# A change to a kernel

A Trainium2 kernel in raw Bass. Each change is traced through the code before it is run; then its result is given, and at the end why.

## The inputs

From the reference program:

~~~python
kernel_name = 'mk_early_fusion_d2_tok_img768_r4_2fb372'
~~~

The reference program's inputs, by name, type and shape:

~~~text
x: float32 [32, 96, 96, 3]
txt: float32 [32, 77, 192]
L0_tok_gamma: float32 [3840]
L0_tok_beta: float32 [3840]
L0_tok_W: float32 [3840, 192]
L0_tok_b: float32 [192]
L0_attn_w_qkv: float32 [576, 192]
L0_attn_w_proj: float32 [192, 192]
L0_attn_b_proj: float32 [192]
L0_ffn_v_w: float32 [192]
L0_ffn_v_b: float32 []
L0_ffn_gate_w: float32 [192, 8]
L0_ffn_gate_b: float32 [8]
L0_ffn_w1: float32 [8, 192, 768]
L0_ffn_b1: float32 [8, 768]
L0_ffn_w2: float32 [8, 768, 192]
L0_ffn_b2: float32 [8, 192]
L0_ffn_out_w: float32 [2, 192]
L0_ffn_out_b: float32 [192]
L0_ffn_bk_scale: float32 [192]
L1_attn_w_qkv: float32 [576, 192]
L1_attn_w_proj: float32 [192, 192]
L1_attn_b_proj: float32 [192]
L1_ffn_Wr: float32 [192, 8]
L1_ffn_W1: float32 [8, 192, 768]
L1_ffn_b1: float32 [8, 768]
L1_ffn_W2: float32 [8, 768, 192]
L1_ffn_b2: float32 [8, 192]
~~~

## The kernel

This version passes the check below. Parts that the changes do not touch are left out, as marked.

~~~python
from contextlib import ExitStack
import concourse.bass as bass
from concourse import mybir
F32 = mybir.dt.float32
F32R = mybir.dt.float32r
BF16 = mybir.dt.bfloat16
I32 = mybir.dt.int32
U32 = mybir.dt.uint32
ALU = mybir.AluOpType
ACT = mybir.ActivationFunctionType
AX = mybir.AxisListType
P = 128
S = 32
PATCH, CH, SHIFTS = 16, 3, 5
NPATCH = 36
NTXT = 77
T = NPATCH + NTXT
N = S * T
D = 192
HD = D // 2
HEADS, DH = 12, 16
G, R = 3, 4
E, F = 8, 768
FC = F // P
NF = PATCH * PATCH * SHIFTS * CH
NPIX = PATCH * PATCH * CH + 4 * PATCH * CH
KP = 120
NK = NPIX // KP
NTOK = S * NPATCH // P
TILES = 2 * N // P + E
ROW = 208
EPS_TOK, EPS = 1e-3, 1e-5
V_MAX, FEAT_MAX = 3.0, 10.0
UNUSED = 8192
C_EYE, C_TRI, C_ONE, C_IOTA, C_REV = 0, 128, 256, 384, 512
C_P1 = 640
C_IOT = C_P1 + 1
C_IOB = C_IOT + TILES
C_KEY = C_IOB + S
C_CEIL = C_KEY + E
NCEIL = N // P + 1
C_RST = C_CEIL + NCEIL
C_ALT = C_RST + E * S
C_NHALF = C_ALT + T
C_SEL = C_NHALF + S
C_END = C_SEL + S
FEAT_OPS = 13
CHAIN_PER_TILE = 2
CHAIN_TILES = (T - 1) // CHAIN_PER_TILE
class Idx:
    def __init__(self, m, c, U):
        self.m, self.c, self.U = m, c, U
    def __add__(self, o):
        return Idx(self.m, self.c + o, self.U)
    @property
    def val(self):
        return self.c if isinstance(self.m, int) and self.m == 0 else self.U * self.m + self.c
    @property
    def par(self):
        return self.c % self.U
    @property
    def turn(self):
        q = self.c // self.U
        return q if isinstance(self.m, int) and self.m == 0 else self.m + q
    def live(self, n):
        return not (isinstance(self.m, int) and self.m == 0) or 0 <= self.c < n
    def first(self, n):
        return isinstance(self.m, int) and self.m == 0 and self.c < n
def steps(eng, body, first, last, whole, U):
    lo = -(-whole[0] // U)
    hi = max(lo, (whole[1] + 1) // U)
    for k in range(first, lo * U):
        body(Idx(0, k, U))
    if hi > lo:
        with eng.Fori(lo, hi) as m:
            for u in range(U):
                body(Idx(m, u, U))
    for k in range(hi * U, last + 1):
        body(Idx(0, k, U))
def fusion_kernel(nc, ins, out):
    with ExitStack() as ctx:
        def sb(name, shape, dt=F32):
            return ctx.enter_context(nc.sbuf_tensor(name, shape, dt))
        def dram(name, shape, dt=F32):
            return nc.dram_tensor(name, shape, dt, kind="Internal").ap()
        sems = {}
        def sem(name):
            if name not in sems:
                sems[name] = ctx.enter_context(nc.semaphore(name))
            return sems[name]
# ... lines 91 to 93 left out
        feat_d = dram("feat_d", (3, N))
        ps = ctx.enter_context(nc.psum_tensor("ps", [P, 8, 512], F32))
        cst = sb("cst", [P, C_END])
        eye = cst[:, C_EYE:C_EYE + P]
        ones_bf = sb("ones_bf", [P, P], BF16)
        tri_bf = sb("tri_bf", [P, P], BF16)
        w1 = sb("w1", [HD + 1, 2, E * F])
        w2 = sb("w2", [P, E * FC, D])
        b2 = sb("b2", [P, E * D])
        wqh = sb("wqh", [HD, 2, 2 * G, P], F32R)
        wql = sb("wql", [HD, 2, 2 * G, P], F32R)
        wvh = sb("wvh", [HD, 2, D], F32R)
        wvl = sb("wvl", [HD, 2, D], F32R)
        wpr = sb("wpr", [HD, 2, D])
        wqr = sb("wqr", [HD, 2, 2 * G, P])
        wvr = sb("wvr", [HD, 2, D])
        bpr = sb("bpr", [T, D])
        wg = sb("wg", [HD + 1, 2, E + 1])
        lgt = sb("lgt", [T, S * (E + 1)])
        epst = sb("epst", [P, 2])
        def load(q, dst, src, s, n=16):
            q.dma_start(dst, src).then_inc(sem(s), n)
        UT = 3
        with ExitStack() as early:
            def tb(name, shape, dt=F32):
                return early.enter_context(nc.sbuf_tensor(name, shape, dt))
# ... lines 120 to 130 left out
            tokb = tb("tokb", [1, D])
            tbias = tb("tbias", [P, D])
        H = sb("H", [T, S * D])
        UA = 4
        bst = [sb(f"bst{i}", [T, 6]) for i in range(2)]
        bs2 = [sb(f"bs2{i}", [T, 6]) for i in range(2)]
        mv1 = [sb(f"mv1{i}", [T, 4]) for i in range(2)]
        mv2 = [sb(f"mv2{i}", [T, 4]) for i in range(2)]
        xn = [sb(f"xn{i}", [T, D]) for i in range(2)]
        xTh = [sb(f"xTh{i}", [HD, 2, 2, T], F32R) for i in range(2)]
        xTl = [sb(f"xTl{i}", [HD, 2, 2, T], F32R) for i in range(2)]
        hb = [sb(f"hb{i}", [T, D]) for i in range(2)]
        h2 = [sb(f"h2{i}", [T, D]) for i in range(UA)]
        x2 = [sb(f"x2{i}", [T, ROW]) for i in range(UA)]
        x2T = [sb(f"x2T{i}", [HD + 1, 2, T]) for i in range(2)]
        psc = sb("psc", [T, D])
        wprb = sb("wprb", [P, G, D], BF16)
        wraw = sb("wraw", [P, G, D])
        avec = sb("avec", [2 * S, T * 2])
        xy = sb("xy", [2 * S, T * 2])
# ... lines 151 to 156 left out
        with ExitStack() as mid:
            def ab(name, shape, dt=F32):
                return mid.enter_context(nc.sbuf_tensor(name, shape, dt))
            qT = [ab(f"qT{i}", [P, G, 2, T]) for i in range(2)]
            kT = [ab(f"kT{i}", [P, G, 2, T]) for i in range(2)]
            vv = [ab(f"vv{i}", [T, HEADS, 2 * DH]) for i in range(2)]
            avT = ab("avT", [P, G * T])
            mx = ab("mx", [T, HEADS])
            pr = ab("pr", [T, R, G, T])
            pT = ab("pT", [T, G, R, T])
            rs = ab("rs", [T, HEADS])
            on = ab("on", [T, HEADS, DH])
            oT = ab("oT", [HD, 2, T])
        with ExitStack() as mid:
# ... lines 171 to 184 left out
            CK = 8
# ... lines 186 to 196 left out
        with ExitStack() as mid:
            UM = 4
# ... lines 199 to 230 left out
        def seen(eng, name, L, count):
            eng.wait_ge(sem(name), count + left[name] if L else count)
        def at(tile, i, n, width=None):
            return tile[:, bass.ds(i.val * n, width or n)]
        nhalf = cst[:, C_NHALF:C_NHALF + 1]
        block = ctx.enter_context(nc.Block())
        TOK = dict(first=-2, last=NTOK - 1, whole=(UT, NTOK - 1 - 2), U=UT)
# ... lines 238 to 246 left out
            def step(k):
                i = k + 5
                if i.c >= UT and i.live(NTOK):
                    e.wait_ge(sem("tk_cen"), i.val - 2)
                    load(e, pix[i.par][:, :], ins["pixels"][bass.ds(i.val * P, P), :], f"pix_in{i.par}")
                i = k
                if i.live(NTOK):
                    e.wait_ge(sem("tk_out"), i.val + 1)
                    load(e, tok_d[bass.ds(i.val * P, P), :], tout[i.par][:, :], f"tok_st{i.par}")
# ... lines 256 to 261 left out
            def step(k):
                i = k + 2
                if i.live(NTOK):
                    mu = tmu[i.par]
                    e.wait_ge(sem("tk_var"), i.val + 1)
                    e.tensor_tensor(mu[:, 2:3], mu[:, 1:2], epst[:, 0:1], ALU.add).then_inc(sem("tk_rs"), 1)
                    e.wait_ge(sem("tk_rs"), 2 * i.val + 1)
                    e.tensor_tensor(mu[:, 3:4], mu[:, 2:3], nhalf, ALU.pow).then_inc(sem("tk_rs"), 1)
            steps(e, step, **TOK)
        def tok_vector(e):
            e.wait_ge(sem("consts"), 16)
            e.tensor_copy(ones_bf[:, :], cst[:, C_ONE:C_ONE + P]).then_inc(sem("masks"), 1)
            e.tensor_copy(tri_bf[:, :], cst[:, C_TRI:C_TRI + P]).then_inc(sem("masks"), 1)
            def weights():
                e.wait_ge(sem("gam_in"), 32)
# ... lines 277 to 291 left out
            def centre(i):
                mu = tmu[i.par]
                e.wait_ge(sem(f"pix_in{i.par}"), 16 * (i.turn + 1))
                if not i.first(UT):
                    e.wait_ge(sem("tk_T"), i.val - 2)
                e.tensor_tensor_reduce(cen[i.par][:, :], pix[i.par][:, :], mult[:, :], 1.0 / NF, 0.0,
                                       ALU.mult, ALU.add, mu[:, 0:1]).then_inc(sem("tk_mu"), 1)
                e.wait_ge(sem("tk_mu"), i.val + 1)
                e.tensor_scalar(cen[i.par][:, :], pix[i.par][:, :], mu[:, 0:1], None,
                                ALU.subtract).then_inc(sem("tk_cen"), 1)
            def step(k):
                i = k + 2
                if i.live(NTOK):
                    if i.first(1):
                        e.wait_ge(sem("mult_in"), 16)
                    centre(i)
                i = k + 1
                if i.live(NTOK):
                    e.wait_ge(sem("tk_T"), i.val + 1)
                    if not i.first(2):
                        e.wait_ge(sem("tk_mm"), i.val - 1)
                    e.tensor_copy(zT[i.par][:, NK // 2:, :],
                                  ps[0:KP, 2 * i.par + 1, :].rearrange("p (k t) -> p k t", t=P)
                                  ).then_inc(sem("tk_zd"), 1)
                i = k + 2
                if i.live(NTOK):
                    e.wait_ge(sem("tk_sq"), i.val + 1)
                    e.tensor_tensor_reduce(sq[:, :], sq[:, :], mult[:, :], 1.0 / NF, 0.0,
                                           ALU.mult, ALU.add, tmu[i.par][:, 1:2]).then_inc(sem("tk_var"), 1)
                i = k
                if i.live(NTOK):
                    if i.first(1):
                        weights()
                        e.wait_ge(sem("tbias"), 1)
                    e.wait_ge(sem("tk_mm"), i.val + 1)
                    e.wait_ge(sem("tk_rs"), 2 * i.val + 2)
                    if not i.first(UT):
                        e.wait_ge(sem(f"tok_st{i.par}"), 16 * i.turn)
                    e.scalar_tensor_tensor(out=tout[i.par][:, :], in0=ps[:, 6, 0:D], scalar=tmu[i.par][:, 3:4],
                                           in1=tbias[:, :], op0=ALU.mult, op1=ALU.add).then_inc(sem("tk_out"), 1)
            steps(e, step, **TOK)
        def tok_scalar(e):
            def step(k):
                i = k + 2
                if i.live(NTOK):
                    e.wait_ge(sem("tk_cen"), i.val + 1)
                    if not i.first(1):
                        e.wait_ge(sem("tk_var"), i.val)
                    e.activation(sq[:, :], cen[i.par][:, :], ACT.Square).then_inc(sem("tk_sq"), 1)
                i = k + 1
                if i.live(NTOK):
                    e.wait_ge(sem("tk_T"), i.val + 1)
                    if not i.first(2):
                        e.wait_ge(sem("tk_mm"), i.val - 1)
                    e.copy(zT[i.par][:, 0:NK // 2, :],
                           ps[0:KP, 2 * i.par, :].rearrange("p (k t) -> p k t", t=P)).then_inc(sem("tk_za"), 1)
            steps(e, step, **TOK)
        def tok_tensor(e):
            e.wait_ge(sem("consts"), 16)
            def beta():
                e.wait_ge(sem("gam_in"), 32)
                for s in range(SHIFTS):
                    e.wait_ge(sem(f"wsh_in{s}"), 16)
                    for k in range(NK):
                        mm = e.matmul(ps[0:1, 7, 0:D], gam[:, 1, s, k:k + 1], wsh[:, s, k, :],
                                      start=(s == 0 and k == 0), stop=(s == SHIFTS - 1 and k == NK - 1))
                mm.then_inc(sem("beta_w"), 1)
                e.wait_ge(sem("brow"), 1)
                e.matmul(ps[:, 7, 0:D], cst[0:1, C_ONE:C_ONE + P], brow[:, :],
                         start=True, stop=True).then_inc(sem("beta_b"), 1)
            def step(k):
                i = k + 1
                if i.live(NTOK):
                    e.wait_ge(sem("tk_cen"), i.val + 1)
                    if not i.first(2):
                        e.wait_ge(sem("tk_za"), i.val - 1)
                        e.wait_ge(sem("tk_zd"), i.val - 1)
                    for c in range(NK):
                        mm = e.transpose(ps[0:KP, 2 * i.par + c // 4, (c % 4) * P:(c % 4 + 1) * P],
                                         cen[i.par][:, c * KP:(c + 1) * KP], eye)
                    mm.then_inc(sem("tk_T"), 1)
                i = k
                if i.live(NTOK):
                    if i.first(1):
                        beta()
                        e.wait_ge(sem("weff"), SHIFTS * NK)
                    else:
                        e.wait_ge(sem("tk_out"), i.val)
                    e.wait_ge(sem("tk_za"), i.val + 1)
                    e.wait_ge(sem("tk_zd"), i.val + 1)
                    for c in range(NK):
                        mm = e.matmul(ps[:, 6, 0:D], zT[i.par][:, c, :], weff[:, c, :],
                                      start=(c == 0), stop=(c == NK - 1))
                    mm.then_inc(sem("tk_mm"), 1)
            steps(e, step, **TOK)
        ATT = dict(first=-6, last=S, whole=(4, S - 7), U=UA)
        def att_sync(e, L):
# ... lines 389 to 401 left out
            else:
# ... lines 403 to 405 left out
                load(e, wqr[:, :, :, :], ins["wqk1"], "w_in1")
                load(e, wvr[:, :, :], ins["wv1"], "w_in1")
                load(e, wraw[:, :, :], ins["wpr1"], "w_in1")
                load(e, bpr[:, :], ins["bpr1"], "w_in1")
# ... lines 410 to 419 left out
            def step(k):
                i = k
                if i.live(S):
                    seen(e, "a_h2", L, i.val + 1)
                    load(e, acc_d[L][bass.ds(i.val * T, T), :], h2[i.par][:, :], f"st_h{i.par}")
                i = k + -1
                if i.live(S):
                    seen(e, "a_x2", L, i.val + 1)
                    load(e, rows_d[L][bass.ds(i.val * T, T), :], x2[i.par][:, :], f"st_x{i.par}")
            steps(e, step, **ATT)
        def att_pool(e, L):
            if L == 0:
                e.wait_ge(sem("tk_out"), NTOK)
                e.wait_ge(sem("tk_mm"), NTOK)
                for q in range(UT):
                    e.wait_ge(sem(f"tok_st{q}"), 16 * (NTOK // UT))
                for p in range(UA):
                    e.memset(x2[p][:, D:ROW], 0.0).then_inc(sem("x2_set"), 1)
                for p in range(2):
                    e.memset(vv[p][:, :, :], 1.0).then_inc(sem("v_set"), 1)
                e.wait_ge(sem("x2_set"), UA)
                for p in range(UA):
                    e.memset(x2[p][:, D:D + 1], 1.0).then_inc(sem("x2_set"), 1)
            else:
                e.wait_ge(sem("sp_mm"), S // 2)
                for p in range(2):
                    e.memset(vb[p][:, :, :], 0.0).then_inc(sem("vb_set"), 1)
            e.wait_ge(sem(f"w_in{L}"), 80)
            def rstd(m, mv, i):
                seen(e, m, L, i.val + 1)
                e.tensor_tensor(mv[0:T, 2:3], mv[0:T, 1:2], epst[0:T, 1:2], ALU.add).then_inc(sem(m + "r"), 1)
                seen(e, m + "r", L, 2 * i.val + 1)
                e.tensor_tensor(mv[0:T, 3:4], mv[0:T, 2:3], nhalf[0:T], ALU.pow).then_inc(sem(m + "r"), 1)
            def step(k):
                i = k + 1
                if i.live(S):
                    seen(e, "a_ln", L, i.val + 1)
                    if not i.first(2):
                        seen(e, "a_h2", L, i.val - 1)
                    e.tensor_tensor(hb[i.par % 2][:, :], at(H, i, D), bpr[:, :], ALU.add).then_inc(sem("a_hb"), 1)
                i = k
                if i.live(S):
                    rstd("a_nv", mv2[i.par % 2], i)
                i = k + 6
                if i.live(S):
                    rstd("a_mv", mv1[i.par % 2], i)
            steps(e, step, **ATT)
        def part_view(b):
            return (ps[:, 4, 0:4 * T] if b == 4 else ps[:, 5, 0:2 * T]).rearrange("p (g i t) -> p g i t", i=2, t=T)
        def qk_tile(L, j):
            if L == 0:
                return (qT, kT)[j.c % 2][j.c // 2 % 2]
            return (qTb, kTb)[j.c % 2][j.c // 2 % 2]
        def att_vector(e, L):
            if L == 0:
                e.wait_ge(sem("x2_set"), 2 * UA)
                e.wait_ge(sem("v_set"), 2)
                e.wait_ge(sem("wh"), 2)
                e.tensor_tensor(wql[:, :, :, :], wqr[:, :, :, :], wqh[:, :, :, :], ALU.subtract).then_inc(sem("wl"), 1)
                e.tensor_tensor(wvl[:, :, :], wvr[:, :, :], wvh[:, :, :], ALU.subtract).then_inc(sem("wl"), 1)
            else:
                prepare_vector(e)
            e.wait_ge(sem(f"h_in{L}"), 32 if L == 0 else 16)
            def step(k):
                i = k + -1
                if i.live(S):
                    mv = mv2[i.par % 2]
# ... lines 487 to 490 left out
                    e.tensor_scalar(x2[i.par][:, 0:D], h2[i.par][:, :], mv[:, 0:1], mv[:, 3:4],
                                    ALU.subtract, ALU.mult).then_inc(sem("a_x2"), 1)
                i = k + 5
                if i.live(S):
# ... lines 495 to 498 left out
                    e.tensor_scalar(xn[i.par % 2][:, :], at(H, i, D), mv[:, 0:1], mv[:, 3:4],
                                    ALU.subtract, ALU.mult).then_inc(sem("a_ln"), 1)
                i = k + 6
                if i.live(S):
                    e.bn_stats(bst[i.par % 2][:, :], at(H, i, D)).then_inc(sem("a_bs"), 1)
                i = k + 1
                if i.live(S) and L == 0:
# ... lines 506 to 512 left out
                    e.tensor_tensor(pr[:, :, :, :], sc, mx3.unsqueeze(3).broadcast_to([T, R, G, T]),
                                    ALU.subtract).then_inc(sem("a_sub"), 1)
                if i.live(S) and L == 1:
                    seen(e, "a_s", L, i.val + 1)
# ... lines 517 to 523 left out
                if i.live(S):
# ... lines 525 to 528 left out
                    if L == 0:
                        e.tensor_copy(vv[i.par % 2][:, :, 0:DH], src).then_inc(sem("a_vc"), 1)
                    else:
                        e.tensor_scalar(vb[i.par % 2][:, :, 0:DH], src, 0.0, 0.5,
                                        ALU.is_ge, ALU.subtract).then_inc(sem("a_vc"), 1)
                i = k + 6
                if i.live(S):
                    e.bn_aggr(mv1[i.par % 2][:, 0:2], bst[i.par % 2][:, :]).then_inc(sem("a_mv"), 1)
                j = k + 3
                if j.live(S) and L == 1:
# ... lines 539 to 541 left out
                    for b, gs in ((4, slice(0, 2)), (5, slice(2, 3))):
                        e.tensor_scalar(qk_tile(L, j)[:, gs, :, :], part_view(b), 0.0, 0.5,
                                        ALU.is_ge, ALU.subtract).then_inc(sem("a_qc"), 1)
                i = k
                if i.live(S) and L == 0:
                    av = ps[0:T, 6, 0:G * P].rearrange("n (h d) -> n h d", h=HEADS)
                    seen(e, "a_aT", L, i.val + 1)
                    e.reciprocal(rs[:, :], av[:, :, DH]).then_inc(sem("a_rc"), 1)
                    seen(e, "a_rc", L, i.val + 1)
                    if not i.first(1):
                        seen(e, "a_oT", L, i.val)
                    e.tensor_tensor(on[:, :, :], av[:, :, 0:DH], rs[:, :].unsqueeze(2).broadcast_to([T, HEADS, DH]),
                                    ALU.mult).then_inc(sem("a_on"), 1)
                i = k + 1
                if i.live(S) and L == 0:
                    seen(e, "a_pt", L, i.val + 1)
                    if not i.first(1):
                        seen(e, "a_av", L, i.val)
                    e.tensor_copy(pT[:, 2, :, :], ps[0:T, 2, 0:R * T].rearrange("m (r n) -> m r n", r=R)
                                  ).then_inc(sem("a_pd"), 1)
                i = k + 5
                if i.live(S):
                    seen(e, "a_xc", L, i.val + 1)
                    pb = i.c // 2 % 2
                    e.tensor_tensor(xTl[pb][:, :, i.c % 2, :], ps[0:HD, 4, 0:2 * T].rearrange("p (c t) -> p c t", c=2),
                                    xTh[pb][:, :, i.c % 2, :], ALU.subtract).then_inc(sem("a_xl"), 1)
                i = k
                if i.live(S):
                    seen(e, "a_pj", L, i.val + 1)
                    seen(e, "a_hb", L, i.val + 1)
                    if not i.first(UA):
                        seen(e, f"st_h{i.par}", L, 16 * i.turn)
                    y = ps[0:T, 5, 0:D]
                    if L == 1:
                        e.tensor_tensor(ypr[:, :], y, psc[:, :], ALU.mult).then_inc(sem("a_yp"), 1)
# ... lines 577 to 590 left out
        def att_scalar(e, L):
            if L == 0:
                e.wait_ge(sem("w_in0"), 80)
                e.copy(wqh[:, :, :, :], wqr[:, :, :, :]).then_inc(sem("wh"), 1)
                e.copy(wvh[:, :, :], wvr[:, :, :]).then_inc(sem("wh"), 1)
            else:
                prepare_scalar(e)
            def step(k):
                i = k
                if i.live(S):
                    seen(e, "a_av", L, i.val + 1)
                    if L == 0:
                        if not i.first(1):
                            seen(e, "a_aT", L, i.val)
                        e.copy(avT[:, :], ps[:, 6, 0:G * T]).then_inc(sem("a_ac"), 1)
                    else:
                        if not i.first(1):
                            seen(e, "a_pj", L, i.val)
                        e.copy(oTb[:, :, :], ps[:, 6, 0:G * T].rearrange("p (g t) -> p g t", g=G)
                               ).then_inc(sem("a_oc"), 1)
                i = k + 1
                if i.live(S) and L == 0:
                    seen(e, "a_sub", L, i.val + 1)
                    e.activation(pr[:, :, :, :], pr[:, :, :, :], ACT.Exp).then_inc(sem("a_e"), 1)
                j = k + 3
                if j.live(S) and L == 0:
                    seen(e, "a_qm", L, j.val + 1)
                    if not j.first(UA):
                        seen(e, "a_s", L, j.val - 2)
                    scale = 1.0 if j.c % 2 else DH ** -0.5
                    for b, gs in ((4, slice(0, 2)), (5, slice(2, 3))):
                        e.mul(qk_tile(L, j)[:, gs, :, :], part_view(b), scale).then_inc(sem("a_qc"), 1)
                i = k + -1
                if i.live(S):
                    seen(e, "a_x2T", L, i.val + 1)
                    if not i.first(2):
                        seen(e, "a_g", L, i.val - 1)
                    src = ps[:, 7, 0:2 * T].rearrange("p (c t) -> p c t", c=2)
                    e.copy(x2T[i.par % 2][0:HD, 0, :], src[0:HD, 0, :]).then_inc(sem("a_x2c"), 1)
                    e.copy(x2T[i.par % 2][:, 1, :], src[0:HD + 1, 1, :]).then_inc(sem("a_x2c"), 1)
                i = k + 1
                if i.live(S) and L == 0:
                    seen(e, "a_pt", L, i.val + 1)
                    if not i.first(1):
                        seen(e, "a_av", L, i.val)
                    e.copy(pT[:, 0:2, :, :], ps[0:T, 0:2, 0:R * T].rearrange("m g (r n) -> m g r n", r=R)
                           ).then_inc(sem("a_pa"), 1)
                i = k + 5
                if i.live(S):
                    seen(e, "a_xT", L, i.val + 1)
                    if not i.first(UA):
                        seen(e, "a_v", L, i.val - 2)
                    e.copy(xTh[i.c // 2 % 2][:, :, i.c % 2, :], ps[0:HD, 4, 0:2 * T].rearrange("p (c t) -> p c t", c=2)
                           ).then_inc(sem("a_xc"), 1)
                i = k
                if i.live(S) and L == 0:
                    seen(e, "a_oT", L, i.val + 1)
                    if not i.first(1):
                        seen(e, "a_pj", L, i.val)
                    e.copy(oT[:, :, :], ps[0:HD, 6, 0:2 * T].rearrange("p (c t) -> p c t", c=2)).then_inc(sem("a_oc"), 1)
            steps(e, step, **ATT)
        def att_tensor(e, L):
            if L == 0:
                e.wait_ge(sem("wl"), 2)
            else:
                prepare_tensor(e)
                e.wait_ge(sem("signs"), 5)
            e.wait_ge(sem(f"w_in{L}"), 80)
            passes = ((0, 0), (0, 1), (1, 0)) if L == 0 else ((0, 0), (0, 1))
            wq_, wv_, x_ = (wqh, wql), (wvh, wvl), (xTh, xTl)
            def step(k):
                i = k + 1
                if i.live(S):
                    seen(e, "a_qc", L, 2 * (i.val + 2 - i.c % 2))
                    if not i.first(1):
                        if L == 0:
                            seen(e, "a_pa", L, i.val)
                            seen(e, "a_pd", L, i.val)
                        else:
                            seen(e, "a_sub", L, i.val)
                    pb, u = i.c // 2 % 2, i.c % 2
                    q_, k_ = (qT[pb], kT[pb]) if L == 0 else (kTb[pb], qTb[pb])
                    for g in range(G):
                        for r in range(R):
                            mm = e.matmul(ps[0:T, r, g * T:(g + 1) * T], q_[32 * r:32 * r + DH, g, u, :],
                                          k_[32 * r:32 * r + DH, g, u, :], start=True, stop=True)
                    mm.then_inc(sem("a_s"), 1)
                i = k
                if i.live(S):
                    seen(e, "a_vc", L, i.val + 1)
                    if not i.first(1):
                        seen(e, "a_oc", L, i.val)
                    if L == 0:
                        seen(e, "a_pa", L, i.val + 1)
                        seen(e, "a_pd", L, i.val + 1)
                    else:
                        seen(e, "a_sub", L, i.val + 1)
                    for g in range(G):
                        for r in range(R):
                            v_ = vv[i.par % 2] if L == 0 else vb[i.par % 2]
                            w_ = pT[:, g, r, :] if L == 0 else binq[:, r, g, :]
                            mm = e.matmul(ps[32 * r:32 * r + 32, 6, g * T:(g + 1) * T], v_[:, R * g + r, :], w_,
                                          start=True, stop=True)
                    mm.then_inc(sem("a_av"), 1)
                i = k + 2
                if i.live(S):
                    seen(e, "a_xl", L, i.val + 1)
                    if (k + -2).live(S):
                        seen(e, "a_gc", L, k.val - 1)
# ... lines 700 to 773 left out
                if i.live(S):
# ... lines 775 to 777 left out
                    if L == 0:
                        for c in range(2):
                            mm = e.matmul(ps[0:T, 5, 0:D], oT[:, c, :], wpr[:, c, :], start=(c == 0), stop=(c == 1))
                    else:
                        for g in range(G):
                            mm = e.matmul(ps[0:T, 5, 0:D], oTb[:, g, :], wprb[:, g, :],
                                          start=(g == 0), stop=(g == G - 1))
                    mm.then_inc(sem("a_pj"), 1)
            steps(e, step, **ATT)
        def prepare_scalar(e):
            e.wait_ge(sem("w_in1"), 80)
            e.activation(waq[:, :, :], wqr[:, :, :, :].rearrange("p c j o -> p c (j o)"), ACT.Abs).then_inc(sem("wabs"), 1)
            e.activation(wav[:, :, :], wvr[:, :, :], ACT.Abs).then_inc(sem("wabs"), 1)
            e.activation(wap[:, :, :], wraw[:, :, :], ACT.Abs).then_inc(sem("wabs"), 1)
        def prepare_tensor(e):
            half_w = G * P
            e.wait_ge(sem("wabs"), 3)
            for b in range(2):
                for c in range(2):
                    e.matmul(ps[0:HD, b, 0:half_w], cst[0:HD, C_ONE:C_ONE + HD],
                             waq[:, c, b * half_w:(b + 1) * half_w], start=(c == 0), stop=(c == 1))
            for c in range(2):
                e.matmul(ps[0:HD, 2, 0:D], cst[0:HD, C_ONE:C_ONE + HD], wav[:, c, :], start=(c == 0), stop=(c == 1))
            for g in range(G):
                mm = e.matmul(ps[0:T, 3, 0:D], cst[:, C_ONE:C_ONE + T], wap[:, g, :], start=(g == 0), stop=(g == G - 1))
            mm.then_inc(sem("abs_sum"), 1)
            e.wait_ge(sem("chain"), 4 * (T - 1) + 3)
            e.matmul(ps[0:S, 6, 0:2 * T], cst[0:2 * S, C_SEL:C_SEL + S], xy[:, :], start=True,
                     stop=True).then_inc(sem("chain_b"), 1)
            e.wait_ge(sem("feat_in"), 16)
            e.wait_ge(sem("spg"), 1)
            for i in range(S):
                if i % 2 == 0 and i >= 4:
                    e.wait_ge(sem("sp_add"), i // 2 - 1)
                mm = e.matmul(ps[0:T, 4 + i // 2 % 2, (i % 2) * D:(i % 2 + 1) * D], fT[:, i * T:(i + 1) * T],
                              spg[:, :], start=True, stop=True)
                if i % 2:
                    mm.then_inc(sem("sp_mm"), 1)
        def prepare_vector(e):
            seq = [0]
            def chained(ins_):
                seq[0] += 1
                ins_.then_inc(sem("feats"), 1)
                e.wait_ge(sem("feats"), seq[0])
            fw = xy[0:S, :].rearrange("s (t c) -> s t c", c=2)
            av = avec[0:S, :].rearrange("s (t c) -> s t c", c=2)
            bw = ps[0:S, 6, 0:2 * T].rearrange("s (t c) -> s t c", c=2)
            alt = cst[0:S, C_ALT:C_ALT + T]
            e.wait_ge(sem("chain_b"), 1)
            f = [feat[:, j, :] for j in range(8)]
            chained(e.tensor_tensor(f[0], fw[:, :, 0], bw[:, ::-1, 0], ALU.add))
            chained(e.tensor_tensor(f[0], f[0], av[:, :, 0], ALU.subtract))
            chained(e.tensor_tensor(f[0], f[0], alt, ALU.mult))
            chained(e.tensor_tensor(f[1], fw[:, :, 1], bw[:, ::-1, 1], ALU.add))
            chained(e.tensor_tensor(f[1], f[1], av[:, :, 1], ALU.subtract))
            chained(e.tensor_tensor(f[2], f[0], f[0], ALU.mult))
            chained(e.tensor_tensor(f[3], f[1], f[1], ALU.mult))
# ... lines 835 to 837 left out
            chained(e.scalar_tensor_tensor(out=f[6], in0=f[1], scalar=-1.0, in1=f[4], op0=ALU.mult, op1=ALU.mult))
            chained(e.tensor_scalar(feat[:, 5:7, :], feat[:, 5:7, :], FEAT_MAX, -FEAT_MAX, ALU.min, ALU.max))
            e.memset(f[7], 1.0).then_inc(sem("feats"), 1)
            e.wait_ge(sem("abs_sum"), 1)
            e.tensor_scalar(wqr[:, :, :, :], wqr[:, :, :, :], 0.0, 0.5, ALU.is_ge, ALU.subtract).then_inc(sem("signs0"), 1)
            e.tensor_scalar(wvr[:, :, :], wvr[:, :, :], 0.0, 0.5, ALU.is_ge, ALU.subtract).then_inc(sem("signs0"), 1)
            e.wait_ge(sem("signs0"), 2)
            for c in range(2):
                two = lambda w: w[:, c, :, :].rearrange("p (b j) o -> p b (j o)", b=2)
                e.scalar_tensor_tensor(out=two(wqh), in0=ps[0:HD, 0:2, 0:G * P], scalar=0.0, in1=two(wqr),
                                       op0=ALU.is_gt, op1=ALU.mult).then_inc(sem("signs"), 1)
                e.scalar_tensor_tensor(out=wvh[:, c, :], in0=ps[0:HD, 2, 0:D], scalar=0.0, in1=wvr[:, c, :],
                                       op0=ALU.is_gt, op1=ALU.mult).then_inc(sem("signs"), 1)
            e.tensor_scalar(wprb[:, :, :], wraw[:, :, :], 0.0, 0.5, ALU.is_ge, ALU.subtract).then_inc(sem("signs"), 1)
            e.tensor_scalar(psc[:, :], ps[0:T, 3, 0:D], 4.0 / D, None, ALU.mult).then_inc(sem("psc"), 1)
            e.wait_ge(sem("sp_in"), 32)
            e.tensor_tensor(spg[:, :], spw[:, :], bks[:, :], ALU.mult).then_inc(sem("spg"), 1)
            e.wait_ge(sem("h_in1"), 16)
            for j in range(S // 2):
                hj = H[:, 2 * j * D:2 * (j + 1) * D]
                e.wait_ge(sem("sp_mm"), j + 1)
# ... lines 859 to 862 left out
        KB = 2 * S
        def route_vector(e, L):
            seq = [0]
            def chained(ins_):
                seq[0] += 1
                ins_.then_inc(sem(f"r_dve{L}"), 1)
                e.wait_ge(sem(f"r_dve{L}"), seq[0])
            def bc(x, axis, shape):
                return x.unsqueeze(axis).broadcast_to(shape)
            TSE, TES = [T, S, E], [T, E, S]
            seen(e, "a_gc", L, S)
            lg = lgt[:, :].rearrange("t (s e) -> t s e", e=E + 1)
            keys = bc(cst[0:T, C_KEY:C_KEY + E], 1, TSE)
            if L == 0:
                chained(e.tensor_scalar(vcol[:, :], lg[:, :, E], V_MAX, -V_MAX, ALU.min, ALU.max))
# ... lines 878 to 887 left out
            chained(e.tensor_tensor(msk[:, :, :].rearrange("t e s -> t s e"), sel[0][:, :, :], sel[1][:, :, :], ALU.add))
            e.tensor_tensor(wts[:, 0, :], top[1][:, :], top[0][:, :], ALU.subtract).then_inc(sem("r_gap"), 1)
            seen(e, "r_cnt", L, 1)
            within = ps[0:T, 0, 0:E * S]
# ... lines 892 to 948 left out
        def route_tensor(e, L):
# ... lines 950 to 952 left out
            e.matmul(ps[0:T, 0, 0:E * S], tri_bf[0:T, 0:T], m, start=True, stop=True)
            e.matmul(ps[0:T, 1, 0:E * S], ones_bf[0:T, 0:T], m, start=True, stop=True).then_inc(sem("r_cnt"), 1)
            if L == 0:
                e.matmul(ps[0:S, 6, 0:T], vcol[:, :], eye[0:T, 0:T], start=True, stop=True)
                e.matmul(ps[S:2 * S, 6, 0:T], vcol[:, :], cst[0:T, C_REV:C_REV + T], start=True,
                         stop=True).then_inc(sem("vrow"), 1)
            for c in range(KB // CK):
                seen(e, "r_l", L, c + 1)
# ... lines 961 to 967 left out
        def route_scalar(e, L):
            seen(e, "r_gap", L, 1)
            e.activation(wts[:, 1, :], wts[:, 0, :], ACT.Exp).then_inc(sem("r_exp"), 1)
        def route_sync(e, L):
            for p in range(UA):
                seen(e, f"st_x{p}", L, 16 * (S // UA))
            e.wait_ge(sem(f"r_dve{L}"), ROUTE_COMB[L])
            load(e, rows_d[L].rearrange("(s t) c -> t s c", t=T)[:, :, D + 1:D + 1 + E], comb[:, :, :], f"comb{L}")
        EXP = dict(first=-2, last=TILES - 1, whole=(4, TILES - 1 - 4), U=UM)
# ... lines 977 to 982 left out
            def copy_index(cur_, table, count, i):
                e.tensor_copy(cur_[i.par][:, :], at(table, i, 1)).then_inc(sem(count), 1)
            def gather(i):
                e.indirect_dma_start(out=xg[i.par][:, :], out_offset=None, in_=rows_d[L],
                                     in_offset=bass.IndirectOffsetOnAxis(ap=gcur[i.par][:, :], axis=0),
                                     bounds_check=bound, oob_is_err=False).then_inc(sem(f"m_g{i.par}"), 16)
# ... lines 989 to 996 left out
            def step(k):
                i = k
                seen(e, "m_si", L, i.val + 1)
                seen(e, "m_yw", L, i.val + 1)
                if not i.first(1):
                    seen(e, "m_sc", L, 16 * i.val)
                if (k + 1).live(TILES):
                    copy_index(scur, sidx, "m_si", k + 1)
                e.indirect_dma_start(out=acc_d[L], out_offset=bass.IndirectOffsetOnAxis(ap=scur[i.par][:, :], axis=0),
                                     in_=yw[i.par][:, :], in_offset=None, bounds_check=bound, oob_is_err=False,
                                     compute_op=ALU.add).then_inc(sem("m_sc"), 16)
                i = k + UM
                if i.live(TILES):
                    seen(e, "m_gi", L, i.val + 1)
                    seen(e, "m_xT", L, k.val + 1)
                    if (i + 1).live(TILES):
                        seen(e, f"m_g{(k + 1).par}", L, 16 * ((k + 1).turn + 1))
                        copy_index(gcur, gidx, "m_gi", i + 1)
                    gather(i)
            steps(e, step, first=0, last=TILES - 1, whole=(4, TILES - 1 - 5), U=UM)
            seen(e, "m_sc", L, 16 * TILES)
        def expert_of(e, i):
            return e.value_load(eti[0:1, bass.ds(i.val, 1)], min_val=0, max_val=E - 1)
# ... lines 1020 to 1022 left out
            def step(k):
                i = k
                if i.live(TILES):
                    seen(e, "m_act", L, 2 * i.val + 2)
                    for c in range(FC):
                        mm = e.transpose(ps[:, 2 + c // 3, (c % 3) * P:(c % 3 + 1) * P], hact[:, c * P:(c + 1) * P], eye)
                    mm.then_inc(sem("m_hT"), 1)
                i = k + 2
                if i.live(TILES):
                    seen(e, f"m_g{i.par}", L, 16 * (i.turn + 1))
                    if not i.first(1):
                        seen(e, "m_xc", L, 2 * i.val)
                    e.transpose(ps[0:HD, 5, 0:P], xg[i.par][:, 0:HD], eye)
                    e.transpose(ps[0:HD + 1, 5, P:2 * P], xg[i.par][:, HD:D + 1], eye).then_inc(sem("m_xT"), 1)
                i = k + 1
                if i.live(TILES):
                    ex = expert_of(e, i)
                    seen(e, "m_xc", L, 2 * i.val + 2)
                    for b in range(2):
                        for c in range(2):
                            kk = HD + c
                            w = w1[0:kk, c, bass.ds(ex * F + b * (F // 2), F // 2)]
                            mm = e.matmul(ps[:, b, 0:F // 2], xgT[i.par][0:kk, c, :], w, start=(c == 0), stop=(c == 1))
                        mm.then_inc(sem("m_up"), 1)
                i = k
                if i.live(TILES):
                    ex = expert_of(e, i)
                    seen(e, "m_hc", L, i.val + 1)
                    seen(e, "m_hd", L, i.val + 1)
                    if not i.first(1):
                        seen(e, "m_y", L, i.val)
                    w2f = w2[:, :, :].rearrange("p c d -> p (c d)")
                    for c in range(FC):
                        mm = e.matmul(ps[:, 4, 0:D], hTs[:, c, :], w2f[:, bass.ds(ex * (FC * D) + c * D, D)],
                                      start=(c == 0), stop=(c == FC - 1))
                    mm.then_inc(sem("m_dn"), 1)
            steps(e, step, **EXP)
        def exp_scalar(e, L):
            func = ACT.Gelu_apprx_tanh if L == 0 else ACT.Relu
            def step(k):
                i = k
                if i.live(TILES):
                    seen(e, "m_hT", L, i.val + 1)
                    if not i.first(1):
                        seen(e, "m_dn", L, i.val)
                    e.copy(hTs[:, 0:3, :], ps[:, 2, 0:3 * P].rearrange("p (c t) -> p c t", c=3)).then_inc(sem("m_hc"), 1)
                i = k + 2
                if i.live(TILES):
                    seen(e, "m_xT", L, i.val + 1)
                    if not i.first(UM):
                        seen(e, "m_up", L, 2 * (i.val - 3))
                    src = ps[:, 5, 0:2 * P].rearrange("p (c t) -> p c t", c=2)
                    e.copy(xgT[i.par][0:HD, 0, :], src[0:HD, 0, :]).then_inc(sem("m_xc"), 1)
                    e.copy(xgT[i.par][:, 1, :], src[0:HD + 1, 1, :]).then_inc(sem("m_xc"), 1)
                i = k + 1
                if i.live(TILES):
                    for b in range(2):
                        seen(e, "m_up", L, 2 * i.val + b + 1)
                        if b == 0 and not i.first(1):
                            seen(e, "m_hT", L, i.val)
                        e.activation(hact[:, b * (F // 2):(b + 1) * (F // 2)], ps[:, b, 0:F // 2], func
                                     ).then_inc(sem("m_act"), 1)
# ... lines 1085 to 1111 left out
            def step(k, with_chain):
                i = k
                seen(e, "m_hT", L, i.val + 1)
                if not i.first(1):
                    seen(e, "m_dn", L, i.val)
                e.tensor_copy(hTs[:, 3:, :], ps[:, 3, 0:3 * P].rearrange("p (c t) -> p c t", c=3)).then_inc(sem("m_hd"), 1)
                if with_chain:
                    chain(k, 0)
                    chain(k, 1)
                ex = expert_of(e, i)
                seen(e, "m_dn", L, i.val + 1)
                e.tensor_tensor(yb[:, :], ps[:, 4, 0:D], b2[:, bass.ds(ex * D, D)], ALU.add).then_inc(sem("m_y"), 1)
                seen(e, "m_y", L, i.val + 1)
                if not i.first(UM):
                    seen(e, "m_sc", L, 16 * (i.val - 3))
                e.tensor_scalar(yw[i.par][:, :], yb[:, :], xg[i.par][:, bass.ds(ex + (D + 1), 1)], None,
                                ALU.mult).then_inc(sem("m_yw"), 1)
# ... lines 1129 to 1135 left out
        ROUTE_COMB, ROUTE_ALL = {}, {}
        @block.vector
        def _(e):
            tok_vector(e)
            for L in range(2):
                att_vector(e, L)
                ROUTE_ALL[L] = route_vector(e, L)
                ROUTE_COMB[L] = ROUTE_ALL[L] - 6
                exp_vector(e, L)
        @block.scalar
        def _(e):
            tok_scalar(e)
            for L in range(2):
                att_scalar(e, L)
                route_scalar(e, L)
                exp_scalar(e, L)
        @block.tensor
        def _(e):
            tok_tensor(e)
            for L in range(2):
                att_tensor(e, L)
                route_tensor(e, L)
                exp_tensor(e, L)
        @block.gpsimd
        def _(e):
            tok_pool(e)
            for L in range(2):
                att_pool(e, L)
                exp_pool(e, L)
        @block.sync
        def _(e):
            tok_sync(e)
            for L in range(2):
                att_sync(e, L)
                route_sync(e, L)
def _constants():
# ... lines 1172 to 1184 left out
    c[:, C_RST:C_RST + E * S] = np.tile(np.arange(S) > 0, E)
# ... lines 1186 to 1189 left out
def _rim(a, fill=0):
    import numpy as np
    q = PATCH
    lead = a.shape[:-3]
    parts = (a[..., 1:q + 1, 1:q + 1, :], a[..., 0, 1:q + 1, :], a[..., q + 1, 1:q + 1, :],
             a[..., 1:q + 1, 0, :], a[..., 1:q + 1, q + 1, :])
    return np.concatenate([x.reshape(*lead, -1) for x in parts], axis=-1)
def _layout(a):
# ... lines 1198 to 1207 left out
    def spread(v):
        v = v.reshape(q, q, SHIFTS, CH, -1)
        r = np.zeros((SHIFTS, v.shape[-1], q + 2, q + 2, CH), v.dtype)
        for s, (di, dj) in enumerate(off):
            r[s, :, 1 + di:1 + di + q, 1 + dj:1 + dj + q] = v[:, :, s].transpose(3, 0, 1, 2)
        return _rim(r).transpose(0, 2, 1)
# ... lines 1214 to 1217 left out
    one = np.ones((q * q * SHIFTS * CH, 1), np.int64)
    m = spread(one)[..., 0]
    out["mult"] = np.tile((m > 0).sum(0).astype(np.float32)[None], (P, 1))
    out["L0_tok_b"] = a["L0_tok_b"]
    out["txt"] = a["txt"]
    halves = lambda w: np.ascontiguousarray(w.reshape(2, HD, -1).transpose(1, 0, 2))
    for L in range(2):
        w = a[f"L{L}_attn_w_qkv"].reshape(3, G, R, DH, D)
        pad = z(2, G, R, 32, D)
        pad[:, :, :, :DH] = w[:2]
        out[f"wqk{L}"] = halves(pad.reshape(2 * G * P, D).T).reshape(HD, 2, 2 * G, P)
        out[f"wv{L}"] = halves(w[2].reshape(D, D).T)
        wp = a[f"L{L}_attn_w_proj"].T
        if L == 0:
            out["wpr0"] = halves(wp)
        else:
            pad = z(G, R, 32, D)
            pad[:, :, :DH] = wp.reshape(G, R, DH, D)
            out["wpr1"] = np.ascontiguousarray(pad.reshape(G, P, D).transpose(1, 0, 2))
        out[f"bpr{L}"] = np.tile(a[f"L{L}_attn_b_proj"][None], (T, 1))
        g = z(D + 2, E + 1)
        if L == 0:
# ... lines 1240 to 1242 left out
            g[D, E] = a["L0_ffn_v_b"]
        else:
            g[:D, :E] = a["L1_ffn_Wr"]
        wg = z(HD + 1, 2, E + 1)
        wg[:HD, 0], wg[:, 1] = g[:HD], g[HD:D + 1]
        out[f"wg{L}"] = wg
        u1, c1, u2, c2 = [a[f"L0_ffn_{k}" if L == 0 else f"L1_ffn_{k}"] for k in
                          (("w1", "b1", "w2", "b2") if L == 0 else ("W1", "b1", "W2", "b2"))]
        wu = z(HD + 1, 2, E, F)
        wu[:HD] = u1.reshape(E, 2, HD, F).transpose(2, 1, 0, 3)
# ... lines 1253 to 1255 left out
        out[f"b2_{L}"] = np.tile(c2.reshape(1, E * D), (P, 1))
    out["spec_w"] = np.concatenate([a["L0_ffn_out_w"], a["L0_ffn_out_b"][None]], 0)
    out["spec_s"] = np.tile(a["L0_ffn_bk_scale"][None], (3, 1))
    return {k: np.ascontiguousarray(v) for k, v in out.items()}
def kernel(**inputs):
# ... lines 1261 to 1266 left out
    for name, v in laid.items():
        arrays[f"in_{name}"] = v
        aps[name] = nc.dram_tensor(f"in_{name}", v.shape, mybir.dt.from_np(v.dtype), kind="ExternalInput").ap()
    out = nc.dram_tensor("out", (S, T, D), F32, kind="ExternalOutput").ap()
# ... lines 1271 to 1274 left out
~~~

## The check

Each version is built for the chip and then run in the instruction-level simulator with its race detector on. The run must end, and the outputs must be finite and agree with the reference within bounds. A version can fail by a data race, a semaphore race, a deadlock, NaN or inf, wrong values, a read of memory that it has not written, or a refusal by the build. The simulator fills memory that was never written with NaN and refuses most reads of bytes that still belong to an earlier tile. The race detector takes semaphore waits and drains, with what follows from them, as order. Queue order serves between TensorE's matmuls and transposes, except in the row-tile case below; on another engine it does not order a compute instruction's write after an earlier compute instruction's read, whatever the distance. It also counts as data races, when nothing orders them, two engines on one PSUM bank and 32-partition quadrant, reads included; two matmuls from different row tiles of one tiling mode into one bank and quadrant; and two Pool instructions in which different Q7 cores both read or both write the same 16 partitions, the cores being counted from each operand's start partition. A wait on an engine's compute instruction covers its earlier compute instructions. Most reads of SBUF or PSUM bytes last written under another tensor's name are refused, padding included.

## Change 1, to the kernel above

~~~diff
--- before.py
+++ after.py
@@ -100,13 +100,13 @@
         w1 = sb("w1", [HD + 1, 2, E * F])
         w2 = sb("w2", [P, E * FC, D])
         b2 = sb("b2", [P, E * D])
-        wqh = sb("wqh", [HD, 2, 2 * G, P], F32R)
-        wql = sb("wql", [HD, 2, 2 * G, P], F32R)
-        wvh = sb("wvh", [HD, 2, D], F32R)
-        wvl = sb("wvl", [HD, 2, D], F32R)
+        wqh = sb("wqh", [P, 2, 2 * G, P], F32R)
+        wql = sb("wql", [P, 2, 2 * G, P], F32R)
+        wvh = sb("wvh", [P, 2, D], F32R)
+        wvl = sb("wvl", [P, 2, D], F32R)
         wpr = sb("wpr", [HD, 2, D])
-        wqr = sb("wqr", [HD, 2, 2 * G, P])
-        wvr = sb("wvr", [HD, 2, D])
+        wqr = sb("wqr", [P, 2, 2 * G, P])
+        wvr = sb("wvr", [P, 2, D])
         bpr = sb("bpr", [T, D])
         wg = sb("wg", [HD + 1, 2, E + 1])
         lgt = sb("lgt", [T, S * (E + 1)])
@@ -137,8 +137,8 @@
         mv1 = [sb(f"mv1{i}", [T, 4]) for i in range(2)]
         mv2 = [sb(f"mv2{i}", [T, 4]) for i in range(2)]
         xn = [sb(f"xn{i}", [T, D]) for i in range(2)]
-        xTh = [sb(f"xTh{i}", [HD, 2, 2, T], F32R) for i in range(2)]
-        xTl = [sb(f"xTl{i}", [HD, 2, 2, T], F32R) for i in range(2)]
+        xTh = [sb(f"xTh{i}", [P, 2, 2, T], F32R) for i in range(2)]
+        xTl = [sb(f"xTl{i}", [P, 2, 2, T], F32R) for i in range(2)]
         hb = [sb(f"hb{i}", [T, D]) for i in range(2)]
         h2 = [sb(f"h2{i}", [T, D]) for i in range(UA)]
         x2 = [sb(f"x2{i}", [T, ROW]) for i in range(UA)]
@@ -474,6 +474,9 @@
             if L == 0:
                 e.wait_ge(sem("x2_set"), 2 * UA)
                 e.wait_ge(sem("v_set"), 2)
+                for p in range(2):
+                    e.memset(xTh[p][HD:P, :, :, :].bitcast(F32), 0.0).then_inc(sem("xz"), 1)
+                    e.memset(xTl[p][HD:P, :, :, :].bitcast(F32), 0.0).then_inc(sem("xz"), 1)
                 e.wait_ge(sem("wh"), 2)
                 e.tensor_tensor(wql[:, :, :, :], wqr[:, :, :, :], wqh[:, :, :, :], ALU.subtract).then_inc(sem("wl"), 1)
                 e.tensor_tensor(wvl[:, :, :], wvr[:, :, :], wvh[:, :, :], ALU.subtract).then_inc(sem("wl"), 1)
@@ -563,8 +566,8 @@
                 if i.live(S):
                     seen(e, "a_xc", L, i.val + 1)
                     pb = i.c // 2 % 2
-                    e.tensor_tensor(xTl[pb][:, :, i.c % 2, :], ps[0:HD, 4, 0:2 * T].rearrange("p (c t) -> p c t", c=2),
-                                    xTh[pb][:, :, i.c % 2, :], ALU.subtract).then_inc(sem("a_xl"), 1)
+                    e.tensor_tensor(xTl[pb][0:HD, :, i.c % 2, :], ps[0:HD, 4, 0:2 * T].rearrange("p (c t) -> p c t", c=2),
+                                    xTh[pb][0:HD, :, i.c % 2, :], ALU.subtract).then_inc(sem("a_xl"), 1)
                 i = k
                 if i.live(S):
                     seen(e, "a_pj", L, i.val + 1)
@@ -640,7 +643,7 @@
                     seen(e, "a_xT", L, i.val + 1)
                     if not i.first(UA):
                         seen(e, "a_v", L, i.val - 2)
-                    e.copy(xTh[i.c // 2 % 2][:, :, i.c % 2, :], ps[0:HD, 4, 0:2 * T].rearrange("p (c t) -> p c t", c=2)
+                    e.copy(xTh[i.c // 2 % 2][0:HD, :, i.c % 2, :], ps[0:HD, 4, 0:2 * T].rearrange("p (c t) -> p c t", c=2)
                            ).then_inc(sem("a_xc"), 1)
                 i = k
                 if i.live(S) and L == 0:
@@ -652,10 +655,12 @@
         def att_tensor(e, L):
             if L == 0:
                 e.wait_ge(sem("wl"), 2)
+                e.wait_ge(sem("xz"), 4)
             else:
                 prepare_tensor(e)
                 e.wait_ge(sem("signs"), 5)
             e.wait_ge(sem(f"w_in{L}"), 80)
+            dh = 32 if L == 0 else DH
             passes = ((0, 0), (0, 1), (1, 0)) if L == 0 else ((0, 0), (0, 1))
             wq_, wv_, x_ = (wqh, wql), (wvh, wvl), (xTh, xTl)
             def step(k):
@@ -672,8 +677,8 @@
                     q_, k_ = (qT[pb], kT[pb]) if L == 0 else (kTb[pb], qTb[pb])
                     for g in range(G):
                         for r in range(R):
-                            mm = e.matmul(ps[0:T, r, g * T:(g + 1) * T], q_[32 * r:32 * r + DH, g, u, :],
-                                          k_[32 * r:32 * r + DH, g, u, :], start=True, stop=True)
+                            mm = e.matmul(ps[0:T, r, g * T:(g + 1) * T], q_[32 * r:32 * r + dh, g, u, :],
+                                          k_[32 * r:32 * r + dh, g, u, :], start=True, stop=True)
                     mm.then_inc(sem("a_s"), 1)
                 i = k
                 if i.live(S):
@@ -786,18 +791,18 @@
             steps(e, step, **ATT)
         def prepare_scalar(e):
             e.wait_ge(sem("w_in1"), 80)
-            e.activation(waq[:, :, :], wqr[:, :, :, :].rearrange("p c j o -> p c (j o)"), ACT.Abs).then_inc(sem("wabs"), 1)
-            e.activation(wav[:, :, :], wvr[:, :, :], ACT.Abs).then_inc(sem("wabs"), 1)
+            e.activation(waq[:, :, :], wqr[0:HD, :, :, :].rearrange("p c j o -> p c (j o)"), ACT.Abs).then_inc(sem("wabs"), 1)
+            e.activation(wav[:, :, :], wvr[0:HD, :, :], ACT.Abs).then_inc(sem("wabs"), 1)
             e.activation(wap[:, :, :], wraw[:, :, :], ACT.Abs).then_inc(sem("wabs"), 1)
         def prepare_tensor(e):
             half_w = G * P
             e.wait_ge(sem("wabs"), 3)
             for b in range(2):
                 for c in range(2):
-                    e.matmul(ps[0:HD, b, 0:half_w], cst[0:HD, C_ONE:C_ONE + HD],
+                    e.matmul(ps[:, b, 0:half_w], cst[0:HD, C_ONE:C_ONE + P],
                              waq[:, c, b * half_w:(b + 1) * half_w], start=(c == 0), stop=(c == 1))
             for c in range(2):
-                e.matmul(ps[0:HD, 2, 0:D], cst[0:HD, C_ONE:C_ONE + HD], wav[:, c, :], start=(c == 0), stop=(c == 1))
+                e.matmul(ps[:, 2, 0:D], cst[0:HD, C_ONE:C_ONE + P], wav[:, c, :], start=(c == 0), stop=(c == 1))
             for g in range(G):
                 mm = e.matmul(ps[0:T, 3, 0:D], cst[:, C_ONE:C_ONE + T], wap[:, g, :], start=(g == 0), stop=(g == G - 1))
             mm.then_inc(sem("abs_sum"), 1)
@@ -844,9 +849,9 @@
             e.wait_ge(sem("signs0"), 2)
             for c in range(2):
                 two = lambda w: w[:, c, :, :].rearrange("p (b j) o -> p b (j o)", b=2)
-                e.scalar_tensor_tensor(out=two(wqh), in0=ps[0:HD, 0:2, 0:G * P], scalar=0.0, in1=two(wqr),
+                e.scalar_tensor_tensor(out=two(wqh), in0=ps[:, 0:2, 0:G * P], scalar=0.0, in1=two(wqr),
                                        op0=ALU.is_gt, op1=ALU.mult).then_inc(sem("signs"), 1)
-                e.scalar_tensor_tensor(out=wvh[:, c, :], in0=ps[0:HD, 2, 0:D], scalar=0.0, in1=wvr[:, c, :],
+                e.scalar_tensor_tensor(out=wvh[:, c, :], in0=ps[:, 2, 0:D], scalar=0.0, in1=wvr[:, c, :],
                                        op0=ALU.is_gt, op1=ALU.mult).then_inc(sem("signs"), 1)
             e.tensor_scalar(wprb[:, :, :], wraw[:, :, :], 0.0, 0.5, ALU.is_ge, ALU.subtract).then_inc(sem("signs"), 1)
             e.tensor_scalar(psc[:, :], ps[0:T, 3, 0:D], 4.0 / D, None, ALU.mult).then_inc(sem("psc"), 1)
@@ -1227,6 +1232,8 @@
         pad[:, :, :, :DH] = w[:2]
         out[f"wqk{L}"] = halves(pad.reshape(2 * G * P, D).T).reshape(HD, 2, 2 * G, P)
         out[f"wv{L}"] = halves(w[2].reshape(D, D).T)
+        for k in (f"wqk{L}", f"wv{L}"):
+            out[k] = np.concatenate([out[k], z(P - HD, *out[k].shape[1:])])
         wp = a[f"L{L}_attn_w_proj"].T
         if L == 0:
             out["wpr0"] = halves(wp)
~~~

### Trace

1. The hunks, in order.
- `wqh`, `wql`, `wvh`, `wvl`, `wqr`, `wvr` go from 96 (`HD`) to 128 partitions; bytes per partition are unchanged.
- `xTh`, `xTl` go from 96 to 128 partitions, two buffers each.
- `att_vector`, L == 0: four memsets of partitions 96..127, semaphore `xz`.
- The `xTl` subtract and the `xTh` copy are narrowed to `0:HD`.
- `att_tensor`: `wait_ge(sem("xz"), 4)` for L == 0, and `dh` = 32 (L0) or 16 (L1) in the score matmuls, banks 0..3.
- `prepare_scalar`: Abs reads `wqr[0:HD]` and `wvr[0:HD]`.
- `prepare_tensor`: the column sums of banks 0, 1, 2 go to 128 partitions.
- `prepare_vector`: the gates read 128 partitions of banks 0..2.
- `_layout`: `wqk{L}` and `wv{L}` get 32 zero rows.

2. Space and load shapes. A tile of fewer partitions still reserves its bytes on all 128, so no address moves because of the growth. G = 3, so `wqk` is [96, 2, 6, 128], and `z(P - HD, *out[k].shape[1:])` is [32, 2, 6, 128]; concatenated on axis 0 this gives [128, 2, 6, 128], the shape of `wqr`. `wv` becomes [128, 2, 192], the shape of `wvr`. The helper `z` is defined in a left-out line, but `pad = z(2, G, R, 32, D)` already feeds `wqk` with it, so its dtype serves the same DMA. `P` is the module's 128, as in `np.tile(..., (P, 1))`. The L1 loads are whole-tensor and match. The L0 loads are left out; they must meet `wqr`'s shape.

3. Do the new rows of the split weights get written before L0 reads them? `e.copy(wqh[:, :, :, :], wqr[:, :, :, :])` and the `wql` subtract take whole tensors after `w_in0` reaches 80. Rows 96..127 of `wqr` are DMA zeros, so `wqh` gets 0 and `wql` gets 0 - 0 = 0. PE waits `wl` 2 before any matmul, and that closes it.

4. Are rows 96..127 of the x tiles initialised for every slot? The loop runs p = 0 and p = 1, and each memset covers `[HD:P, :, :, :]`, both c and both u. Four increments of `xz` arrive, and PE waits for 4. No later line writes those rows: the copy and the subtract now name `[0:HD, ...]`. So they stay 0 through L1 as well, where `xz` is not waited again and need not be. Start partition 96 with 32 rows is one quadrant. A Vector memset of float32 into SBUF is legal; `bitcast(F32)` keeps the element size, and the address stays in the same tensor.

5. Could the memsets hit bytes that an `early` tensor still uses? `xTh` is allocated after the early stack closes, so its addresses may be those of `pix`, `cen`, `zT` or similar. The memsets follow `e.wait_ge(sem("x2_set"), 2 * UA)`. Pool increments that after waiting `tk_out` NTOK, `tk_mm` NTOK and the three `tok_st` counts. `tk_mm` covers PE's reads and, through `tk_za` and `tk_zd`, the writers of `zT`. `tk_out` covers Vector's own earlier instructions, the reads of `sq` and `pix` among them; `tk_sq` is waited before it, covering Scalar's Squares. The stores are covered by `tok_st`, the pixel loads by Vector's `pix_in` waits. Nothing is left unordered.

6. Do the memsets race with Scalar's `xTh` copy? The copy covers partitions 0..95, the memsets 96..127: disjoint bytes. Vector's subtract reads and writes only 0..95. The memsets come before `wh` is waited, and Scalar's `wh` copies depend on no Vector signal raised at or after the memsets, so no cycle forms: PE waits `wl` and `xz`, both from Vector, and Vector waits only Pool and Scalar there.

7. The projections with K = 128. Their lines are left out, so the slices of `wq_`, `wv_` and `x_` cannot be read. Full-partition slices give 128 against 128. For L0 the extra rows contribute 0 × 0 and the sum is the same.

8. The scores with `dh` = 32 in L0. For r = 0 the operands are partitions 0..31, for r = 3 partitions 96..127; each begins at a quadrant and K = 32 fills one row strip, the same strip that K = 16 started in. Are rows 16..31 of a strip written? `e.mul(qk_tile(L, j)[:, gs, :, :], part_view(b), scale)` writes all 128 partitions for groups 0..1 and 2, both u. What is there? `pad[:, :, :, :DH] = w[:2]` leaves the upper 16 of every 32 output columns at zero, so their products with finite x are 0 and scaled stay 0. First trip i = 0, middle, and i = 31 read the same kind of tile; `a_qc` at `2 * (i.val + 2 - i.c % 2)` orders both halves: i = 0 waits 4, i = 1 waits 4, i = 2 waits 8. The outputs of different r still go to different banks (`ps[0:T, r, ...]`), so no two row tiles meet in a bank.

9. L1 keeps `dh = DH`. That matters: `tensor_scalar(..., 0.0, 0.5, ALU.is_ge, ALU.subtract)` turns padded zeros into +0.5, which must not enter the dot product. The 16-row slice keeps them out.

10. L1's column sums. `cst[0:HD, C_ONE:C_ONE + P]` is [96, 128] of the block at columns 256..383, and `C_IOTA` starts at 384, so 128 columns stay inside it. The filling lines are left out, but `ones_bf` copies the same 128 columns as ones. The output is 128 partitions by 384 fp32, or 1536 bytes of a 2 KiB bank. The moving operand `waq[:, c, ...]` keeps 96 partitions, matched by `wqr[0:HD]` in its writer.

11. Does quadrant 3 of banks 0..2 collide with anyone? The latest earlier users are in the L0 expert phase: Scalar reads `ps[:, b, 0:F // 2]` and bank 2 at all 128 partitions. PE waits `wabs` 3, increments that Scalar issues after those reads; a wait on an engine's compute instruction covers its earlier compute instructions. Vector reads the banks after `abs_sum`, and PE's scores wait `signs` 5, which is 2 × 2 + 1 and covers all four gate reads. Ordered both ways.

12. L1's extra weight rows. `wqr` rows 96..127 are DMA zeros, then `is_ge` minus 0.5 gives +0.5; the gate multiplies by 0 or 1, so `wqh` holds finite values there. With x rows at exactly 0 (step 4), in both `xTh` and `xTl`, the products are 0. Finite times zero gives no NaN. The `wqr` overwrite follows `abs_sum`, hence Abs and the load. The gate has one PSUM tensor input and one SBUF input, all starting at partition 0, which is legal.

13. Remaining place: the F32R operands now include bytes written by an F32 memset. The Trainium skill does not say that a matmul rejects them, and zero is exact in any rounding, so values cannot shift.

14. Weighing: no fault was followed to a failure. The riskiest new access is PE's read of partitions 96..127 of `xTh` and `xTl`; it is closed by the four memsets and `e.wait_ge(sem("xz"), 4)`, and kept zero by the `[0:HD, ...]` slices. The remainder lies in the unseen projection lines and the bitcast memset. The forecast is a pass.

Verdict before the run: it passes the check (chance of passing: 84 in 100).

### Result

The version passed the check.

## Why change 1 passed

A near version failed with a data race:

~~~text
RaceCondition: Serialization hazard (Pool instruction with Q7 core 6 writing SBUF partitions 96-111 then Pool instruction with Q7 core 0 writing SBUF partitions 96-111): the earlier instruction is Pool instruction #31 and engine Pool is only synchronized with Pool instructions through #25 when the current instruction issues; two Q7 cores both reading, or both writing, the same 16 SBUF partitions at the same time can corrupt data and hang the Pool engine (seen on trn2 hardware). Make the Pool engine wait for the earlier instruction's completion before it issues the current one.
Earlier instruction:
[cut]
~~~

From that version to this one:

~~~diff
--- before.py
+++ after.py
@@ -438,7 +438,4 @@
                 for p in range(2):
                     e.memset(vv[p][:, :, :], 1.0).then_inc(sem("v_set"), 1)
-                for p in range(2):
-                    e.memset(xTh[p][HD:P, :, :, :].bitcast(F32), 0.0).then_inc(sem("xz"), 1)
-                    e.memset(xTl[p][HD:P, :, :, :].bitcast(F32), 0.0).then_inc(sem("xz"), 1)
                 e.wait_ge(sem("x2_set"), UA)
                 for p in range(UA):
@@ -478,4 +475,7 @@
                 e.wait_ge(sem("x2_set"), 2 * UA)
                 e.wait_ge(sem("v_set"), 2)
+                for p in range(2):
+                    e.memset(xTh[p][HD:P, :, :, :].bitcast(F32), 0.0).then_inc(sem("xz"), 1)
+                    e.memset(xTl[p][HD:P, :, :, :].bitcast(F32), 0.0).then_inc(sem("xz"), 1)
                 e.wait_ge(sem("wh"), 2)
                 e.tensor_tensor(wql[:, :, :, :], wqr[:, :, :, :], wqh[:, :, :, :], ALU.subtract).then_inc(sem("wl"), 1)
@@ -661,4 +661,5 @@
                 e.wait_ge(sem("signs"), 5)
             e.wait_ge(sem(f"w_in{L}"), 80)
+            dh = 32 if L == 0 else DH
             passes = ((0, 0), (0, 1), (1, 0)) if L == 0 else ((0, 0), (0, 1))
             wq_, wv_, x_ = (wqh, wql), (wvh, wvl), (xTh, xTl)
@@ -677,6 +678,6 @@
                     for g in range(G):
                         for r in range(R):
-                            mm = e.matmul(ps[0:T, r, g * T:(g + 1) * T], q_[32 * r:32 * r + 32, g, u, :],
-                                          k_[32 * r:32 * r + 32, g, u, :], start=True, stop=True)
+                            mm = e.matmul(ps[0:T, r, g * T:(g + 1) * T], q_[32 * r:32 * r + dh, g, u, :],
+                                          k_[32 * r:32 * r + dh, g, u, :], start=True, stop=True)
                     mm.then_inc(sem("a_s"), 1)
                 i = k
~~~

The riskiest place is the zeroing of partitions 96..127 of `xTh` and `xTl`: every L0 projection slot that spans the new rows needs it, and, with no Pool wait for the earlier memsets before it, the choice of engine decides whether it is safe. Here the four memsets `e.memset(xTh[p][HD:P, :, :, :].bitcast(F32), 0.0)` and its `xTl` twin run on Vector, after `x2_set` reaches `2 * UA`. PE waits `xz` 4, and the `[0:HD, ...]` copy and subtract keep the rows zero afterwards.

In the near version the same four memsets ran on Pool, directly after the `x2` and `vv` memsets and before `e.wait_ge(sem("x2_set"), UA)`. Those earlier memsets start at partition 0 and cover T = 113, so Q7 core 6 writes partitions 96-111. A memset starting at `HD` = 96 gives the same partitions to core 0. The message reports that: core 6, then core 0, with Pool synchronized only through #25 while the earlier instruction is #31. That #31 is one of the `vv` or `x2` memsets is likely; the message does not name the tensor.

That the cores are counted from the operand's start is the check's statement, and that a wait is needed between the two is the message's; the GPSIMD page adds that consecutive Pool instructions are no barrier between cores. Moving the memsets to Vector removes the Pool pair. The diff's other change, `dh` in the score matmuls, touches TensorE only and has no part in this message.

The trace in hindsight. The forecast was right. Step 4 decided it: four `xz` increments, all slots covered, and a Vector memset of one quadrant; it named the engine without weighing the Pool hazard. Step 5 closed reuse of the early addresses through `x2_set` and the Pool waits behind it. The recounts hold: `a_qc` 4, 4, 8; `signs` 5; 1536 bytes. Step 7 rested on left-out projection lines, step 2 on the left-out L0 loads and `z`, step 10 on the left-out filling of the ones block. The pass settles for the build and the simulator the shapes and the F32R doubt of step 13; it settles nothing for a run on a chip.

To carry over. When a change zeroes added partitions with a memset starting above partition 0, check which engine runs it: on Pool, count the Q7 cores from the operand's start partition against every Pool write not yet waited for, even one to another tensor.
